# A change to a kernel

A Trainium2 kernel in raw Bass. Each change is traced through the code before it is run; then its result is given, and at the end why.

## The inputs

From the reference program:

~~~python
kernel_name = 'mk_decoder_preln_d4_seqx_r8_5da453'
~~~

The reference program's inputs, by name, type and shape:

~~~text
x: float32 [32, 128, 128]
ctx_1024: float32 [32, 128, 128]
mask_BxS2_ik0: int32 [32, 128]
mask_BxSxS2_fk0: float32 [32, 128, 128]
L0_attn_in_proj_w: float32 [800, 128]
L0_attn_conv_w: float32 [512, 4]
L0_attn_conv_b: float32 [512]
L0_attn_dt_bias: float32 [32]
L0_attn_A_log: float32 [32]
L0_attn_D_skip: float32 [32]
L0_attn_norm_w: float32 [256]
L0_attn_out_proj_w: float32 [128, 256]
L0_attn_ln_w: float32 [128]
L0_attn_ln_b: float32 [128]
L0_xattn_Wq1: float32 [128, 512]
L0_xattn_Wk1: float32 [128, 512]
L0_xattn_Wv1: float32 [128, 512]
L0_xattn_Wk2: float32 [128, 512]
L0_xattn_Wv2: float32 [128, 512]
L0_xattn_Wo: float32 [512, 128]
L0_xattn_bo: float32 [128]
L0_ffn_gate_w: float32 [16, 128]
L0_ffn_gate_bias: float32 [16]
L0_ffn_Wg: float32 [16, 64, 128]
L0_ffn_Wu: float32 [16, 64, 128]
L0_ffn_Wd: float32 [16, 128, 64]
L0_ffn_Ws_g: float32 [128, 128]
L0_ffn_Ws_u: float32 [128, 128]
L0_ffn_Ws_d: float32 [128, 128]
L1_attn_Wc_down: float32 [128, 64]
L1_attn_Wq_up: float32 [64, 128]
L1_attn_Wkv_up: float32 [64, 16]
L1_attn_Wc_proj: float32 [128, 128]
L1_xattn_Wq: float32 [128, 128]
L1_xattn_bq: float32 [128]
L1_xattn_Wk: float32 [128, 128]
L1_xattn_bk: float32 [128]
L1_xattn_Wv: float32 [128, 128]
L1_xattn_bv: float32 [128]
L1_xattn_Wo: float32 [128, 128]
L1_xattn_bo: float32 [128]
L1_ffn_rw1: float32 [128, 128]
L1_ffn_rb1: float32 [128]
L1_ffn_rw2: float32 [128, 8]
L1_ffn_rb2: float32 [8]
L1_ffn_ew1: float32 [8, 128, 256]
L1_ffn_eb1: float32 [8, 256]
L1_ffn_ew2: float32 [8, 256, 128]
L1_ffn_eb2: float32 [8, 128]
L2_attn_wq: float32 [128, 128]
L2_attn_bq: float32 [128]
L2_attn_wk: float32 [128, 128]
L2_attn_bk: float32 [128]
L2_attn_wv: float32 [128, 128]
L2_attn_bv: float32 [128]
L2_xattn_wq: float32 [128, 128]
L2_xattn_wk: float32 [128, 128]
L2_xattn_wv: float32 [128, 128]
L2_xattn_fc_w: float32 [128, 128]
L2_xattn_fc_b: float32 [128]
L2_xattn_rel_table: float32 [511, 16]
L2_ffn_Wr: float32 [128, 8]
L2_ffn_Wu: float32 [7, 128, 512]
L2_ffn_Wg: float32 [7, 128, 512]
L2_ffn_Wd: float32 [7, 512, 128]
L2_ffn_Wu_s: float32 [128, 512]
L2_ffn_Wg_s: float32 [128, 512]
L2_ffn_Wd_s: float32 [512, 128]
L3_attn_key_param: float32 [1, 32, 128]
L3_attn_Wq: float32 [128, 128]
L3_attn_bq: float32 [128]
L3_attn_Wk: float32 [128, 128]
L3_attn_bk: float32 [128]
L3_attn_Wv: float32 [128, 128]
L3_attn_bv: float32 [128]
L3_attn_Wo: float32 [128, 128]
L3_attn_bo: float32 [128]
L3_xattn_Wout: float32 [128, 128]
L3_xattn_bout: float32 [128]
L3_ffn_weight_q: int8 [128, 128]
L3_ffn_weight_scale: float32 [128]
L3_ffn_bias: float32 [128]
~~~

## The kernel

This version passes the check below. Parts that the changes do not touch are left out, as marked.

~~~python
import concourse.bass as bass
import concourse.mybir as mybir
import numpy as np
from contextlib import ExitStack
F32 = mybir.dt.float32
BF16 = mybir.dt.bfloat16
ALU = mybir.AluOpType
ACT = mybir.ActivationFunctionType
AX = mybir.AxisListType
NB = 32
T = 128
D = 128
GROUP = 4
NG = NB // GROUP
BANK = 512
# ... lines 16 to 26 left out
    def sbuf(self, name, shape, dtype=F32):
        return self.ctx.enter_context(self.nc.sbuf_tensor(f"{self.name}_{name}", shape, dtype, side=self.side))
    def psum(self, name, shape, dtype=F32):
        return self.ctx.enter_context(self.nc.psum_tensor(f"{self.name}_{name}", shape, dtype))
    def sem(self, name):
        handle = self.nc.alloc_semaphore(f"{self.name}_{name}")
        self.sems.append(handle)
        return handle
# ... lines 35 to 40 left out
        self.eng, self.sem, self.n, self.base = eng, sem, 0, 0
    def then(self, ins):
        self.n += 1
        ins.then_inc(self.sem, 1)
        self.eng.wait_ge(self.sem, self.base + self.n)
def groups(eng, order, body, n=NG):
    body(0, True)
    if order is not None:
        per, order.n = order.n, 0
# ... lines 50 to 54 left out
def pipelined(eng, order, start, body, per=None):
    start()
    before = order.n if order is not None else 0
# ... lines 58 to 68 left out
        order.base, order.n = base + (NG // 2 - 1) * 2 * per, 0
    body(NG - 1, 1, True)
def bcast(ap, shape, axis):
    return ap.unsqueeze(axis).broadcast_to(shape)
def layernorm_stats(nc, dve, order, x, i, stats, moments, pad, count=GROUP):
    for u in range(count):
        last = nc.vector.bn_stats(stats[:, u, :], x[:, i * count + u, :])
# ... lines 76 to 78 left out
        last = nc.vector.bn_aggr(moments[:, u, :], stats[:, u, :])
# ... lines 80 to 86 left out
        last = nc.vector.tensor_scalar(h[:, u, :], x[:, i * count + u, :], moments[:, u, 0:1], rstd[:, u:u + 1],
                                       ALU.subtract, ALU.mult)
    return last
HEADS = 16
HD = D // HEADS
HALF = HEADS // 2
UNITS = 2 * GROUP
QUAD = 32
OWN = 4 * (4 * QUAD + HD)
def attention16_biased(nc, name, x, const, w, at, ctx_t):
    scale = float(HD) ** -0.5
    UNITS16 = 2 * NB
    with ExitStack() as ctx:
        L = Layer(nc, ctx, name, at.side)
# ... lines 101 to 106 left out
        q_t = L.sbuf("q_t", [D, 2, GROUP * T])
# ... lines 108 to 112 left out
        bias = L.sbuf("bias", [T, HEADS, T])
# ... lines 114 to 118 left out
        update = L.sbuf("update", [T, GROUP, D])
# ... lines 120 to 126 left out
        normed = L.sem("normed")
# ... lines 128 to 148 left out
        TURN_H, QUERIES, KEYS, VALUES, PROJECT = 1, 2, 3, 4, 6
# ... lines 150 to 167 left out
                        last = nc.tensor.transpose(p_misc[:, u * T:(u + 1) * T], h[:, u, :], const["ident"][:, :])
# ... lines 169 to 188 left out
                def scores(g):
                    s, half = divmod(g, 2)
                    j, u = divmod(s, GROUP)
                    pe.wait_ge(spread_ready, s + 1)
                    if g >= 2:
                        pe.wait_ge(taken, g - 1)
                    for k in range(2):
                        strip = slice(QUAD * (2 * half + k), QUAD * (2 * half + k + 1))
                        last = nc.tensor.matmul(p_score[g % 2][:, k, :, :], q_t[strip, j % 2, u * T:(u + 1) * T],
                                                spread[strip, s % 4, :, :], start=True, stop=True)
                    last.then_inc(scored, 1)
# ... lines 200 to 401 left out
def attention16_turned(nc, name, x, const, w, at, ctx_t=None, latent=False, causal=False, key_mask=False,
                       qkv_bias=False, out_bias=False):
    scale = float(HD) ** -0.5
    with ExitStack() as ctx:
        L = Layer(nc, ctx, name, at.side)
# ... lines 407 to 413 left out
        q_t = L.sbuf("q_t", [D, 2, GROUP * T])
# ... lines 415 to 427 left out
        update = L.sbuf("update", [T, GROUP, D])
        scaled_bq = L.sbuf("scaled_bq", [D, 1])
# ... lines 430 to 445 left out
        normed = L.sem("normed")
# ... lines 447 to 457 left out
        reduced = L.sem("reduced")
# ... lines 459 to 476 left out
        TURN_H, LATENT, QUERIES, KEYS, VALUES, PROJECT = 1, 2, 3, 4, 5, 7
        with nc.Block() as block:
# ... lines 479 to 497 left out
                        last = nc.tensor.transpose(p_misc[:, u * T:(u + 1) * T], h[:, u, :], const["ident"][:, :])
# ... lines 499 to 526 left out
                def scores(b):
                    q = b // GROUP % 2
                    pe.wait_ge(spread_k_ready, b + 1)
                    if b >= 1:
                        pe.wait_ge(top_t_ready, b)
                    if b >= 2:
                        pe.wait_ge(expd, 2 * b - 3)
                    for i in range(4):
                        out, row = score_buffer(b, i // 2)[:, i % 2, :, :], slice(QUAD * i, QUAD * i + 1)
                        if causal:
                            nc.tensor.matmul(out, ident_b[:, :], bcast(causal_b[:, :], [T, 4, T], 1), start=True, stop=False)
                        if key_mask:
                            nc.tensor.matmul(out, ones_b[row, :], bcast(mask_f[row, q, tokens(b)], [1, 4, T], 1),
                                             start=True, stop=False)
                    for i in range(4):
                        nc.tensor.matmul(score_buffer(b, i // 2)[:, i % 2, :, :], q_t[strip_of(i), q, tokens(b)],
                                         spread_k[strip_of(i), b % 2, :, :], start=not masks, stop=True).then_inc(scored, 1)
# ... lines 544 to 616 left out
            def _(act):
# ... lines 618 to 641 left out
                def exponentials(b):
                    if b >= 2:
                        act.wait_ge(weighed, b - 1)
                    for half in range(2):
                        act.wait_ge(shifted, 4 * b + 2 * half + 2)
                        bias = {"bias": mask_col[:, b:b + 1]} if key_mask else {}
# ... lines 648 to 719 left out
                    nc.vector.tensor_copy(ident_b[:, :], const["ident"][:, :])
# ... lines 721 to 788 left out
def attention8(nc, name, x, const, w, at, ctx_t):
    HEADS8, HD8, KEYS, BLOCKS = 8, 64, 2 * T, 4
    PER = 3 * BLOCKS
    with ExitStack() as ctx:
        L = Layer(nc, ctx, name, at.side)
# ... lines 794 to 800 left out
        q_t = L.sbuf("q_t", [T, 2, BLOCKS, GROUP * T])
        keys = L.sbuf("keys", [T, 2, BLOCKS, GROUP, KEYS])
# ... lines 803 to 809 left out
        update = L.sbuf("update", [T, D])
# ... lines 811 to 818 left out
        normed = L.sem("normed")
# ... lines 820 to 859 left out
        with nc.Block() as block:
# ... lines 861 to 869 left out
            def _(pe):
# ... lines 871 to 880 left out
                        last = nc.tensor.transpose(out[:, u * T:(u + 1) * T], h[:, u, :], const["ident"][:, :])
# ... lines 882 to 896 left out
                def scores(g):
                    s, half = divmod(g, 2)
                    j, u = divmod(s, GROUP)
                    pe.wait_ge(evicted, slot["qk", j, 5 + 6 * half] + 1)
                    if g >= 2:
                        pe.wait_ge(expd, g - 1)
                    for b in (2 * half, 2 * half + 1):
                        for odd in range(2):
                            rows = slice(HD8 * odd, HD8 * (odd + 1))
                            last = nc.tensor.matmul(p_score[g % 2][:, odd, b % 2 * KEYS:(b % 2 + 1) * KEYS],
                                                    q_t[rows, j % 2, b, u * T:(u + 1) * T], keys[rows, j % 2, b, u, :],
                                                    start=True, stop=True)
                    last.then_inc(scored, 1)
# ... lines 910 to 1114 left out
def experts(nc, name, x, const, w, at, kind):
# ... lines 1116 to 1121 left out
    PAIRS, ROWS = NG // 2, 2 * GROUP
# ... lines 1123 to 1126 left out
    with ExitStack() as ctx:
        L = Layer(nc, ctx, name, at.side)
# ... lines 1129 to 1164 left out
        normed = L.sem("normed")
# ... lines 1166 to 1195 left out
        with nc.Block() as block:
# ... lines 1197 to 1200 left out
            def _(pe):
# ... lines 1202 to 1208 left out
                        last = nc.tensor.transpose(p_misc[:, u * T:(u + 1) * T], h[:, g % 2, u, :], const["ident"][:, :])
# ... lines 1210 to 1216 left out
                def route_logits(j):
# ... lines 1218 to 1220 left out
                    for n in range(2):
                        source = h_t[:, (2 * j + n) % 4, :] if gated else r1[:, n, :]
                        for u in range(GROUP):
                            row = n * GROUP + u
# ... lines 1225 to 1227 left out
                def turn_weights(g):
# ... lines 1229 to 1233 left out
                    for u in range(GROUP):
                        row = g % 2 * GROUP + u
# ... lines 1236 to 1320 left out
            def _(act):
# ... lines 1322 to 1354 left out
                for k in range(NS):
# ... lines 1356 to 1359 left out
                    bias = {} if gated else {"bias": w["eb1"][:, k % steps:k % steps + 1]}
# ... lines 1361 to 1380 left out
            def _(dve):
# ... lines 1382 to 1388 left out
                flat = lambda t: t[:, :, :].rearrange("p u g -> p (u g)")
# ... lines 1390 to 1551 left out
def experts_attention(nc, name, x, const, w, at):
# ... lines 1553 to 1556 left out
    PAIRS, ROWS = NG // 2, 2 * GROUP
    NS = NG * steps
    when = dict(out_before=1, turn=(2, 4), r1=(6, 8), logits=10, route=(12, 14, 16, 19), out=18, weights=(23, 25))
    scale = float(D) ** -0.5
    BASE = [2 * steps * (g // 2) + (when["out"] + 1, 2 * steps + when["out_before"] + 1)[g % 2] for g in range(NG)]
    END = BASE[NG - 1] + 15
    def group_at(k, off):
        return BASE.index(k - off) if k - off in BASE else None
    with ExitStack() as ctx:
        L = Layer(nc, ctx, name, at.side)
# ... lines 1567 to 1601 left out
        q_t = L.sbuf("q_t", [D, GROUP * T])
# ... lines 1603 to 1611 left out
        normed = L.sem("normed")
# ... lines 1613 to 1652 left out
        with nc.Block() as block:
# ... lines 1654 to 1657 left out
            def _(pe):
# ... lines 1659 to 1665 left out
                        last = nc.tensor.transpose(p_misc[:, u * T:(u + 1) * T], h[:, g % 2, u, :], const["ident"][:, :])
# ... lines 1667 to 1673 left out
                def route_logits(j):
                    pe.wait_ge(h_t_ready, 2 * j + 2)
                    pe.wait_ge(r1_ready, 2 * j + 2)
                    for n in range(2):
                        source = r1[:, n, :]
                        for u in range(GROUP):
                            row = n * GROUP + u
# ... lines 1681 to 1683 left out
                def turn_weights(g):
# ... lines 1685 to 1689 left out
                    for u in range(GROUP):
                        row = g % 2 * GROUP + u
# ... lines 1692 to 1729 left out
                        last = nc.tensor.transpose(p_att[0][:, u * T:(u + 1) * T], a_h[:, u, :], const["ident"][:, :])
# ... lines 1731 to 1751 left out
                        last = nc.tensor.transpose(p_att[1][:, u * T:(u + 1) * T], probs[:, u, :], const["ident"][:, :])
# ... lines 1753 to 1820 left out
            def _(act):
# ... lines 1822 to 1843 left out
                def att_copy_queries_keys(g):
# ... lines 1845 to 1847 left out
                    nc.scalar.activation(k_t[:, :], p_att[0][:, :], ACT.Identity, bias=w["bk"][:, 0:1]).then_inc(k_ready, 1)
                def att_exponent(g):
                    act.wait_ge(shifted, g + 1)
                    nc.scalar.activation(probs[:, :, :], probs[:, :, :], ACT.Exp, scale=scale).then_inc(expd, 1)
# ... lines 1852 to 1870 left out
                for k in range(NS):
# ... lines 1872 to 1875 left out
                    nc.scalar.activation(act_out[:, k % 4, :], p_gate[k % 2][:, :], ACT.Silu,
                                         bias=w["eb1"][:, k % steps:k % steps + 1]).then_inc(acted, 1)
# ... lines 1878 to 1899 left out
            def _(dve):
# ... lines 1901 to 1906 left out
                def route_top(j, part):
                    if part == 0:
# ... lines 1909 to 1913 left out
                        nc.vector.tensor_tensor(left[:, :, :], raw[:, :, :], bcast(best[:, :, 0], [T, ROWS, n_exp], 2),
                                                ALU.subtract).then_inc(logits_read, 1)
# ... lines 1916 to 1948 left out
                def norm_apply(g):
                    dve.wait_ge(rstd_ready, g + 1)
                    layernorm_apply(nc, x, g, moments[:, g % 2, :, :], rstd[:, g % 2, :], h[:, g % 2, :, :])\
                        .then_inc(normed, 1)
                def add_h(g):
                    dve.wait_ge(normed, g + 1)
# ... lines 1955 to 1974 left out
                def att_shift(g):
                    dve.wait_ge(scored, g + 1)
                    order.then(nc.vector.tensor_reduce(top[:, :], by_token(p_att[0][:, :]), AX.X, ALU.max))
                    nc.vector.tensor_tensor(probs[:, :, :], by_token(p_att[0][:, :]), bcast(top[:, :], [T, GROUP, T], 2),
                                            ALU.subtract).then_inc(shifted, 1)
# ... lines 1980 to 2061 left out
def experts_routed(nc, name, x, const, w, at):
# ... lines 2063 to 2066 left out
    ROWS = TILES * T + NB * T
# ... lines 2068 to 2072 left out
    with ExitStack() as ctx:
        L = Layer(nc, ctx, name, at.side)
# ... lines 2075 to 2124 left out
        normed = L.sem("normed")
# ... lines 2126 to 2155 left out
        with nc.Block() as block:
# ... lines 2157 to 2176 left out
            def _(pe):
                pe.wait_ge(at.loaded, at.count)
                pe.wait_ge(setup, 2)
                def turn_h(j):
                    pe.wait_ge(normed, j + 1)
# ... lines 2182 to 2184 left out
                        last = nc.tensor.transpose(p_turn[j % 2][:, u * T:(u + 1) * T], h[:, j * GROUP + u, :], const["ident"][:, :])
# ... lines 2186 to 2222 left out
                        last = nc.tensor.transpose(p_turn[1][:, u * T:(u + 1) * T], out_t[:, u * T:(u + 1) * T], const["ident"][:, :])
# ... lines 2224 to 2242 left out
                def turn_tile(t):
# ... lines 2244 to 2248 left out
                    nc.tensor.transpose(p_turn[0][:, 0:T], tile_h[:, t % LOADS, :], const["ident"][:, :]).then_inc(tile_turned, 1)
# ... lines 2250 to 2345 left out
            def _(dve):
# ... lines 2347 to 2349 left out
                nc.vector.tensor_copy(before_b[:, :], w["before"][:, :])
# ... lines 2351 to 2358 left out
                def norm_apply(j):
                    dve.wait_ge(rstd_ready, j + 1)
                    layernorm_apply(nc, x, j, moments[:, j, :, :], rstd[:, j, :], h[:, j * GROUP:(j + 1) * GROUP, :])\
                        .then_inc(normed, 1)
# ... lines 2363 to 2490 left out
def state_space(nc, name, x, const, w, at):
    NH, P8, NC = 32, 8, 4
    QH = 8
    QUAD = 32
# ... lines 2495 to 2497 left out
    TAPS = 4
    TILE = 64
    with ExitStack() as ctx:
        L = Layer(nc, ctx, name, at.side)
# ... lines 2502 to 2535 left out
        ones = L.sbuf("ones", [T, 2])
# ... lines 2537 to 2545 left out
        normed = L.sem("normed")
# ... lines 2547 to 2585 left out
        def group_at(g, step):
            i, off = divmod(g - step, NU)
            return i if off == 0 and 0 <= i < NG else None
# ... lines 2589 to 2592 left out
        with nc.Block() as block:
# ... lines 2594 to 2597 left out
            def _(pe):
# ... lines 2599 to 2603 left out
                def turn_h(k):
                    pe.wait_ge(normed, k + 1)
                    out = ring(slot_of(TURNED, k))
                    for u in range(GROUP):
                        last = nc.tensor.transpose(out[:, 0, u * T:(u + 1) * T], h[:, u, :], const["ident"][:, :])
# ... lines 2609 to 2732 left out
            def _(act):
# ... lines 2734 to 2739 left out
                def norm_apply(k):
# ... lines 2741 to 2744 left out
                    for u in range(GROUP):
                        last = nc.scalar.activation(h[:, u, :], x[:, k * GROUP + u, :], ACT.Identity, bias=offset[:, u:u + 1],
                                                    scale=rstd[:, u:u + 1])
                    last.then_inc(normed, 1)
                def apply_output(i):
                    act.wait_ge(o_offset_ready, i + 1)
                    for u in range(GROUP):
                        last = nc.scalar.activation(o[:, u, :], o[:, u, :], ACT.Identity, bias=o_offset[:, u:u + 1],
                                                    scale=o_rstd[:, u:u + 1])
                    last.then_inc(o_ready, 1)
                def pad_block(k, c):
# ... lines 2756 to 2761 left out
                    nc.scalar.activation(conv[:, k % 2, c, :, :], source, ACT.Identity, bias=w["conv_b"][:, c:c + 1],
                                         scale=w["conv_w"][:, c, TAPS - 1:TAPS]).then_inc(evicted, 1)
                def time_exp(k):
                    act.wait_ge(dt_in, k + 1)
                    nc.scalar.activation(dt_raw[:, :, :], dt_raw[:, :, :], ACT.Exp, scale=-1.0).then_inc(dt_exp, 1)
# ... lines 2767 to 2810 left out
            def _(dve):
# ... lines 2812 to 2823 left out
                        nc.vector.tensor_scalar(skip[:, b, :], const["ident"][:, :], w["d_skip"][:, b:b + 1], None, ALU.mult)
# ... lines 2825 to 2832 left out
                def norm_offset(k):
                    dve.wait_ge(rstd_ready, k + 1)
                    if k >= 1:
                        dve.wait_ge(normed, k)
# ... lines 2837 to 2954 left out
            def _(pool):
# ... lines 2956 to 2958 left out
                def add_h(k):
                    pool.wait_ge(normed, k + 1)
# ... lines 2961 to 2978 left out
                def norm_scale(k):
                    if k >= 1:
                        pool.wait_ge(normed, k)
# ... lines 2982 to 3014 left out
def sparse_cross_quantized(nc, name, x, const, w, at, aps):
    S = 32
    ROWS = GROUP * HEADS
    LI = 16
    MAGIC = 12582912.0
    scale = float(HD) ** -0.5
    cross_scale = 1.0 / 32.0
    with ExitStack() as ctx:
        L = Layer(nc, ctx, name, at.side)
        stats = [L.sbuf(f"stats{n}", [T, GROUP, 6]) for n in range(3)]
        moments = [L.sbuf(f"moments{n}", [T, GROUP, 2]) for n in range(3)]
        pad = [L.sbuf(f"pad{n}", [T, 1]) for n in range(3)]
# ... lines 3027 to 3033 stand in the diff
        keys = L.sbuf("keys", [D, HEADS, S])
# ... lines 3035 to 3042 stand in the diff
        offset = [L.sbuf(f"offset{n}", [T, GROUP]) for n in range(3)]
        a_t = L.sbuf("a_t", [T, 4, GROUP * T])
        o_of = L.sbuf("o_of", [T, 4, LI, S])
# ... lines 3046 to 3055 left out
        ones = L.sbuf("ones", [1, T])
# ... lines 3057 to 3063 left out
        p_hq = L.psum("p_hq", [T, BANK])
        p_out = L.psum("p_out", [T, GROUP, D])
        p_s = [L.psum(f"p_s{n}", [T, BANK]) for n in range(4)]
        p_cross = L.psum("p_cross", [T, BANK])
        p_quant = L.psum("p_quant", [T, BANK])
# ... lines 3069 to 3071 left out
        normed = [L.sem(f"normed{n}") for n in range(3)]
        h_turned = [L.sem(f"h_turned{n}") for n in range(2)]
        h_t_ready = [L.sem(f"h_t_ready{n}") for n in range(2)]
        proj = L.sem("proj")
# ... lines 3076 to 3082 stand in the diff
        turned_out = L.sem("turned_out")
        weighed = L.sem("weighed")
# ... lines 3085 to 3089 left out
        kv_ready = L.sem("kv_ready")
        stepped = L.sem("stepped")
        kept = L.sem("kept")
# ... lines 3093 to 3113 left out
        quant_scaled = L.sem("quant_scaled")
        wq_ready = L.sem("wq_ready")
        added = L.sem("added")
        dve_order = L.sem("dve_order")
        SPARSE, CROSS, QUANT = 0, 1, 2
# ... lines 3119 to 3133 stand in the diff
                return blocks[:, :, 0:p], blocks[:, :, p:2 * p]
            inner = blocks[:, :, k:2 * p - k].rearrange("p b (m e) -> p b m e", e=2 * k)
            return inner[:, :, :, 0:k], inner[:, :, :, k:2 * k]
        def ends(t, p, k):
            return bass.AP(t.tensor, t.offset, [t.ap[0], [2 * p, ROWS * S // (2 * p)], [2 * p - k, 2], [1, k]])
# ... lines 3139 to 3141 left out
        with nc.Block() as block:
# ... lines 3143 to 3164 left out
            def _(pe):
                pe.wait_ge(at.loaded, at.count)
                nc.tensor.matmul(p_hq[:, 0:S], w["wk"][:, :], w["key_t"][:, :], start=True, stop=True)\
                    .then_inc(kv_done, 1)
                pe.wait_ge(kv_ready, 2)
                nc.tensor.matmul(p_hq[:, 0:D], k_rep[:, :, :], w["wv"][:, :], start=True, stop=True).then_inc(kv_done, 1)
# ... lines 3171 to 3176 stand in the diff
                def queries(k):
                    pe.wait_ge(h_t_ready[SPARSE], k + 1)
                    nc.tensor.matmul(p_hq[:, :], w["wq"][:, :], h_t[SPARSE][:, :], start=True, stop=True).then_inc(proj, 1)
                strip = lambda b: slice(32 * b, 32 * b + 32)
# ... lines 3181 to 3198 stand in the diff
                            .then_inc(turned, 1)
                def weigh(k, b):
                    pe.wait_ge(turned_out, 4 * k + b + 1)
                    nc.tensor.matmul(p_s[b][:, :], vals_of[:, b, :], a_t[:, b, :], start=True, stop=True).then_inc(weighed, 1)
# ... lines 3203 to 3214 left out
                        last = nc.tensor.transpose(p_out[:, u, :], y_t[:, u * T:(u + 1) * T], const["ident"][:, :])
                    last.then_inc(out_done, 1)
                def cross_turn_h(k):
                    pe.wait_ge(normed[CROSS], k + 1)
# ... lines 3219 to 3221 left out
                        last = nc.tensor.transpose(p_cross[:, u * T:(u + 1) * T], h[CROSS][:, u, :], const["ident"][:, :])
# ... lines 3223 to 3233 left out
                        last = nc.tensor.transpose(p_cross[:, u * T:(u + 1) * T], probs[:, u, :], const["ident"][:, :])
# ... lines 3235 to 3245 left out
                        last = nc.tensor.transpose(p_cross[:, u * T:(u + 1) * T], att[:, u, :], const["ident"][:, :])
                    last.then_inc(att_turned, 1)
                def cross_output(k):
                    pe.wait_ge(att_t_ready, k + 1)
                    nc.tensor.matmul(p_cross[:, :], ones[:, :], bcast(w["cross_bo"][0:1, :], [1, GROUP, D], 1), start=True, stop=False)
                    for u in range(GROUP):
                        last = nc.tensor.matmul(p_cross[:, u * D:(u + 1) * D], att_t[:, u * T:(u + 1) * T],
                                                w["cross_wo"][:, :], start=False, stop=(u == GROUP - 1))
# ... lines 3254 to 3259 stand in the diff
                        last = nc.tensor.transpose(p_quant[:, u * T:(u + 1) * T], q[:, u, :], const["ident"][:, :])
                    last.then_inc(q_turned, 1)
                def product(k):
# ... lines 3263 to 3265 left out
                    for u in range(GROUP):
                        last = nc.tensor.matmul(p_quant[:, u * D:(u + 1) * D], q8_t[:, u * T:(u + 1) * T], wq8[:, :],
# ... lines 3268 to 3290 stand in the diff
                        cross_scores(k)
                    if (k := group_at(g, IN_CROSS + 7)) is not None:
                        cross_transposes(k)
                    if (k := group_at(g, IN_CROSS + 8)) is not None:
                        cross_values(k)
                    if (k := group_at(g, IN_CROSS + 9)) is not None:
                        turn_att(k)
                    if (k := group_at(g, IN_CROSS + 10)) is not None:
                        cross_output(k)
                    if (k := group_at(g, IN_QUANT + 6)) is not None:
# ... lines 3301 to 3306 stand in the diff
                def norm_apply(layer, k):
                    act.wait_ge(offset_ready[layer], k + 1)
                    if k >= 1:
                        act.wait_ge(rounded if layer == QUANT else h_turned[layer], k)
                    for u in range(GROUP):
# ... lines 3312 to 3317 stand in the diff
                def clip_turned(k, b):
                    act.wait_ge(turned, 4 * k + b + 1)
                    nc.scalar.activation(a_t[:, b, :], p_s[b][:, :], ACT.Relu).then_inc(turned_out, 1)
                def copy_weighed(k, b):
                    act.wait_ge(weighed, 4 * k + b + 1)
                    nc.scalar.copy(o_of[:, b, :, :].rearrange("p l t -> p t l"),
                                   p_s[b][:, :].rearrange("p (t l) -> p t l", l=LI)).then_inc(o_of_ready, 1)
                def copy_projected(k, hb):
                    act.wait_ge(projected, 4 * k + hb + 1)
                    nc.scalar.activation(
                        y_t[:, :].rearrange("p (u b q o) -> p b u q o", u=GROUP, b=4, q=4)[:, :, :, hb, :],
                        p_s[hb][:, 0:T].rearrange("p (b u o) -> p b u o", b=4, u=GROUP),
                        ACT.Identity, bias=w["bo"][:, 0:1]).then_inc(y_t_ready, 1)
                def copy_h(k):
                    act.wait_ge(h_turned[SPARSE], k + 1)
# ... lines 3333 to 3339 stand in the diff
                    nc.scalar.copy(z[:, u * HEADS:(u + 1) * HEADS, :], p_s[u][:, :]).then_inc(z_ready, 1)
                def keep_ends(k, n):
                    m = KEEPS.index(n)
                    half, gap = STEPS[n]
                    src, dst = step_buffers(k, n)
# ... lines 3345 to 3350 stand in the diff
                    nc.scalar.copy(h_t[CROSS][:, :], p_cross[:, :]).then_inc(h_t_ready[CROSS], 1)
                def exponent(k):
# ... lines 3353 to 3355 left out
                    for u in range(GROUP):
                        last = nc.scalar.activation(probs[:, u, :], p_cross[:, u * T:(u + 1) * T], ACT.Exp, bias=minus_top[:, u:u + 1],
                                                    scale=cross_scale, accum_out=total[:, u:u + 1])
# ... lines 3359 to 3373 left out
                def magnitude(k):
                    act.wait_ge(normed[QUANT], k + 1)
                    nc.scalar.activation(mag[:, :, :], h[QUANT][:, :, :], ACT.Abs).then_inc(mag_ready, 1)
                def copy_quant(k):
                    act.wait_ge(q_turned, k + 1)
                    nc.scalar.copy(q8_t[:, :], p_quant[:, :]).then_inc(q8_t_ready, 1)
                def scale_output(k):
# ... lines 3381 to 3383 left out
                    for u in range(GROUP):
                        last = nc.scalar.activation(out8[:, u, :], p_quant[:, u * D:(u + 1) * D], ACT.Copy, scale=scale8[:, u:u + 1])
                    last.then_inc(quant_scaled, 1)
                for g in range(FIRST, END):
# ... lines 3388 to 3401 stand in the diff
                    if (k := group_at(g, BEFORE + 4)) is not None:
                        copy_h(k)
                    if (k := group_at(g, BEFORE + 5)) is not None:
                        copy_queries(k)
                    for u in range(GROUP):
                        if (k := group_at(g, BEFORE + 6 + u // 2)) is not None:
# ... lines 3408 to 3424 left out
                    if (k := group_at(g, IN_QUANT + 7)) is not None:
                        copy_quant(k)
                    if (k := group_at(g, IN_QUANT + 8)) is not None:
                        scale_output(k)
            @block.vector
# ... lines 3430 to 3435 stand in the diff
                    nc.vector.scalar_tensor_tensor(offset[layer][:, :], moments[layer][:, :, 0], -1.0, rstd[layer][:, :],
                                                   ALU.mult, ALU.mult).then_inc(offset_ready[layer], 1)
# ... lines 3438 to 3447 stand in the diff
                    nc.vector.tensor_tensor(keys[:, :, :], bcast(k_t[:, :], [D, HEADS, S], 1),
                                            bcast(const["head_of"][:, :], [D, HEADS, S], 2), ALU.mult)
                    order.then(nc.vector.memset(vals_of[:, :, :], 0.0))
                    dve.wait_ge(kv_done, 2)
                    order.then(nc.vector.tensor_tensor(vals[:, :], p_hq[:, 0:D], w["bv"][:, :], ALU.add))
                    nc.vector.memset(minus_tau[:, :, :, :].rearrange("p u b i -> p (u b i)"), 0.0)
                    for b in range(4):
                        rows = slice(32 * b, 32 * b + 32)
                        nc.vector.tensor_copy(spread[rows, :, :], bcast(const["ident"][rows, 32 * b:32 * b + 4], [32, 4, S], 2))
# ... lines 3457 to 3461 left out
                    last.then_inc(kv_ready, 1)
                def sort(k, n):
                    if n == 0:
# ... lines 3465 to 3470 stand in the diff
                    nc.vector.tensor_tensor(da, a, b, ALU.max)
                    last = nc.vector.tensor_tensor(db, a, b, ALU.min)
# ... lines 3473 to 3492 stand in the diff
                def cross_top(k):
                    dve.wait_ge(cross_scored, k + 1)
                    order.then(nc.vector.tensor_reduce(minus_top[:, :], by_token(p_cross[:, :]), AX.X, ALU.max, negate=True))
# ... lines 3496 to 3518 left out
                def quant_add(k):
                    dve.wait_ge(quant_scaled, k + 1)
# ... lines 3521 to 3525 left out
                for g in range(FIRST, END):
# ... lines 3527 to 3539 stand in the diff
                    if g == FIRST:
# ... lines 3541 to 3543 left out
                    if (k := group_at(g, BEFORE + 2)) is not None:
# ... lines 3545 to 3566 left out
            def _(pool):
                def norm_scale(layer, k):
                    layernorm_rstd(nc, pool, stats_ready[layer], k, const["minus_half"], moments[layer], rstd[layer])\
                        .then_inc(rstd_ready[layer], 1)
# ... lines 3571 to 3596 left out
TABLE = [
# ... lines 3598 to 3625 left out
    (8, "wo", "l3a_wo", 0, False),
    (8, "bq", "l3a_bq", 0, False),
# ... lines 3628 to 3634 stand in the diff
    (1, "wv1", "L0_xattn_Wv1", 0, False),
# ... lines 3636 to 3693 left out
def lay_out(a):
# ... lines 3695 to 3777 left out
    o["mam_less"] = o["mam_less"].reshape(T, 2)
    o["l3a_key"] = c(a["L3_attn_key_param"][0].T)
    for n in "qkv":
        o[f"L3_attn_W{n}"] = a[f"L3_attn_W{n}"]
    by_slot = np.pad(a["L3_attn_Wo"].reshape(16, HD, D).transpose(1, 0, 2), ((0, 32 - HD), (0, 0), (0, 0)))
# ... lines 3783 to 3789 stand in the diff
def claim(nc, aps, ctx, layer, side, const):
    tiles, jobs = {}, []
    for of, key, name, parts, wide in TABLE:
        if of != layer:
# ... lines 3794 to 3813 left out
        const = {}
# ... lines 3815 to 3864 left out
~~~

## The check

Each version is built for the chip and then run in the instruction-level simulator with its race detector on. The run must end, and the outputs must be finite and agree with the reference within bounds. A version can fail by a data race, a semaphore race, a deadlock, NaN or inf, wrong values, a read of memory that it has not written, or a refusal by the build. The simulator fills memory that was never written with NaN and refuses most reads of bytes that still belong to an earlier tile.

## Change 1, to the kernel above

~~~diff
--- before.py
+++ after.py
@@ -3027,7 +3027,7 @@
         rstd = [L.sbuf(f"rstd{n}", [T, GROUP]) for n in range(3)]
         h = [L.sbuf(f"h{n}", [T, GROUP, D]) for n in range(3)]
         h_t = [L.sbuf(f"h_t{n}", [D, GROUP * T]) for n in range(2)]
-        q_t = L.sbuf("q_t", [D, 2, GROUP * T])
+        q_t = L.sbuf("q_t", [D, 3, GROUP * T])
         scaled_bq = L.sbuf("scaled_bq", [D, 1])
         k_t = L.sbuf("k_t", [D, S])
         k_rep = L.sbuf("k_rep", [D, 4, S])
@@ -3035,8 +3035,8 @@
         vals = L.sbuf("vals", [T, D])
         vals_of = L.sbuf("vals_of", [T, 4, T])
         z = L.sbuf("z", [T, ROWS, S])
-        srt = [L.sbuf(f"srt{n}", [T, ROWS, S]) for n in range(2)]
-        starts = L.sbuf("starts", [T, ROWS, S])
+        srt = [L.sbuf(f"srt{n}", [T, ROWS, S]) for n in range(3)]
+        ranked_t = L.sbuf("ranked_t", [T, GROUP, GROUP * T])
         minus_tau = L.sbuf("minus_tau", [T, GROUP, 4, S])
         tau_t = L.sbuf("tau_t", [T, GROUP * T])
         spread = L.sbuf("spread", [T, 4, S])
@@ -3076,7 +3076,11 @@
         q_ready = L.sem("q_ready")
         scored = L.sem("scored")
         z_ready = L.sem("z_ready")
-        tau_ready = L.sem("tau_ready")
+        sorted_ready = L.sem("sorted_ready")
+        ranked_turned = L.sem("ranked_turned")
+        ranked_t_ready = L.sem("ranked_t_ready")
+        averaged = L.sem("averaged")
+        reduced = L.sem("reduced")
         tau_turned = L.sem("tau_turned")
         tau_t_ready = L.sem("tau_t_ready")
         turned = L.sem("turned")
@@ -3119,15 +3123,15 @@
         STEPS = [(p, k) for p in (1, 2, 4, 8, 16) for k in (16, 8, 4, 2, 1) if k <= p]
         KEEPS = [n for n, (p, k) in enumerate(STEPS) if k < p]
         SORTED = len(STEPS)
-        SCAN, INVERSE, TAU = SORTED, SORTED + 1, SORTED + 2
-        PERIOD = TAU + 1
-        BEFORE, BEHIND, IN_CROSS, IN_QUANT = -12, TAU + 1, TAU + 13, TAU + 25
+        PERIOD = SORTED
+        BEFORE, BEHIND, IN_CROSS, IN_QUANT = -16, SORTED + 7, SORTED + 16, SORTED + 32
         FIRST, END = BEFORE, (NG - 1) * PERIOD + IN_QUANT + 10
         def group_at(g, step):
             k, off = divmod(g - step, PERIOD)
             return k if off == 0 and 0 <= k < NG else None
         def step_buffers(k, n):
-            return (srt[(n - 1) % 2][:, :, :] if n else z[:, :, :]), srt[n % 2][:, :, :]
+            m = SORTED * k + n
+            return (srt[(m - 1) % 3][:, :, :] if n else z[:, :, :]), srt[m % 3][:, :, :]
         def pairs(t, p, k):
             blocks = t.rearrange("p r s -> p (r s)").rearrange("p (b e) -> p b e", e=2 * p)
             if k == p:
@@ -3171,6 +3175,8 @@
                 pe.wait_ge(kv_ready, 3)
                 def turn_h(k):
                     pe.wait_ge(normed[SPARSE], k + 1)
+                    if k >= 2:
+                        pe.wait_ge(ranked_t_ready, 4 * (k - 2) + 3)
                     for u in range(GROUP):
                         last = nc.tensor.transpose(p_hq[:, u * T:(u + 1) * T], h[SPARSE][:, u, :], const["ident"][:, :])
                     last.then_inc(h_turned[SPARSE], 1)
@@ -3181,18 +3187,40 @@
                 def scores(k):
                     pe.wait_ge(q_ready, k + 1)
                     for u in range(GROUP):
-                        nc.tensor.matmul(p_s[u][:, :], q_t[:, k % 2, u * T:(u + 1) * T], keys[:, :, :], start=True, stop=True)\
+                        nc.tensor.matmul(p_s[u][:, :], q_t[:, k % 3, u * T:(u + 1) * T], keys[:, :, :], start=True, stop=True)\
                             .then_inc(scored, 1)
+                def turn_ranked(k, u):
+                    if u == 0:
+                        pe.wait_ge(sorted_ready, k + 1)
+                        pe.wait_ge(kept, len(KEEPS) * (k + 1))
+                    if u == 1 and k >= 3:
+                        pe.wait_ge(quant_scaled, k - 2)
+                    if u >= 2:
+                        pe.wait_ge(ranked_t_ready, 4 * k + u - 1)
+                    ranked = step_buffers(k, SORTED - 1)[1]
+                    for b in range(4):
+                        row = u * HEADS + 4 * b
+                        last = nc.tensor.transpose((p_hq, p_quant)[u % 2][:, b * T:(b + 1) * T], ranked[:, row:row + 4, :],
+                                                   const["ident"][:, :])
+                    last.then_inc(ranked_turned, 1)
+                def averages(k, u):
+                    pe.wait_ge(ranked_t_ready, 4 * (k + 1))
+                    if u >= 1:
+                        pe.wait_ge(reduced, 4 * k + u)
+                    for b in range(4):
+                        last = nc.tensor.matmul(p_quant[:, b * T:(b + 1) * T], ranked_t[:, u, b * T:(b + 1) * T],
+                                                w["mean_of"][:, :], start=True, stop=True)
+                    last.then_inc(averaged, 1)
                 def turn_tau(k):
-                    pe.wait_ge(tau_ready, k + 1)
+                    pe.wait_ge(reduced, 4 * (k + 1))
                     for u in range(GROUP):
                         last = nc.tensor.transpose(p_out[:, u, :], minus_tau[:, u, :, :], const["ident"][:, :])
                     last.then_inc(tau_turned, 1)
                 def turned_scores(k):
                     pe.wait_ge(tau_t_ready, k + 1)
-                    pe.wait_ge(z_ready, GROUP * min(k + 2, NG))
+                    pe.wait_ge(z_ready, GROUP * min(k + 3, NG))
                     for b in range(4):
-                        nc.tensor.matmul(p_s[b][:, :], keys[strip(b), 4 * b:4 * b + 4, :], q_t[strip(b), k % 2, :],
+                        nc.tensor.matmul(p_s[b][:, :], keys[strip(b), 4 * b:4 * b + 4, :], q_t[strip(b), k % 3, :],
                                          start=True, stop=False)
                     for b in range(4):
                         nc.tensor.matmul(p_s[b][:, :], spread[strip(b), :, :], tau_t[strip(b), :], start=False, stop=True)\
@@ -3254,6 +3282,7 @@
                     last.then_inc(cross_out, 1)
                 def turn_quant(k):
                     pe.wait_ge(rounded, k + 1)
+                    pe.wait_ge(reduced, 4 * min(k + 3, NG))
                     if k >= 1:
                         pe.wait_ge(quant_scaled, k)
                     for u in range(GROUP):
@@ -3268,23 +3297,26 @@
                                                 start=True, stop=True)
                     last.then_inc(quant_out, 1)
                 for g in range(FIRST, END):
+                    for u in range(GROUP):
+                        if (k := group_at(g, SORTED + u // 2)) is not None:
+                            turn_ranked(k, u)
+                        if (k := group_at(g, SORTED + 2 + u)) is not None:
+                            averages(k, u)
                     if (k := group_at(g, BEHIND)) is not None:
                         turn_tau(k)
                     if (k := group_at(g, BEHIND + 1)) is not None:
                         turned_scores(k)
                     for b in range(4):
-                        if (k := group_at(g, BEHIND + 3 + b)) is not None:
+                        if (k := group_at(g, BEHIND + 3 + b // 2)) is not None:
                             weigh(k, b)
-                    if (k := group_at(g, BEHIND + 8)) is not None:
+                    if (k := group_at(g, BEHIND + 6)) is not None:
                         project(k)
-                    if (k := group_at(g, BEHIND + 10)) is not None:
+                    if (k := group_at(g, BEHIND + 7)) is not None:
                         turn_out(k)
                     if (k := group_at(g, BEFORE + 3)) is not None:
                         turn_h(k)
                     if (k := group_at(g, BEFORE + 4)) is not None:
                         queries(k)
-                    if (k := group_at(g, BEFORE + 5)) is not None:
-                        scores(k)
                     if (k := group_at(g, IN_CROSS + 3)) is not None:
                         cross_turn_h(k)
                     if (k := group_at(g, IN_CROSS + 4)) is not None:
@@ -3301,6 +3333,8 @@
                         turn_quant(k)
                     if (k := group_at(g, IN_QUANT + 7)) is not None:
                         product(k)
+                    if (k := group_at(g, BEFORE + 5)) is not None:
+                        scores(k)
             @block.scalar
             def _(act):
                 act.wait_ge(kv_ready, 3)
@@ -3312,6 +3346,10 @@
                         last = nc.scalar.activation(h[layer][:, u, :], x[:, k * GROUP + u, :], ACT.Identity,
                                                     bias=offset[layer][:, u:u + 1], scale=rstd[layer][:, u:u + 1])
                     last.then_inc(normed[layer], 1)
+                def copy_ranked(k, u):
+                    act.wait_ge(ranked_turned, 4 * k + u + 1)
+                    nc.scalar.activation(ranked_t[:, u, :], (p_hq, p_quant)[u % 2][:, :], ACT.Identity, bias=w["minus_first"][:, 0:1])\
+                        .then_inc(ranked_t_ready, 1)
                 def copy_tau(k):
                     act.wait_ge(tau_turned, k + 1)
                     nc.scalar.copy(tau_t[:, :], p_out[:, :, :]).then_inc(tau_t_ready, 1)
@@ -3333,7 +3371,7 @@
                     nc.scalar.copy(h_t[SPARSE][:, :], p_hq[:, :]).then_inc(h_t_ready[SPARSE], 1)
                 def copy_queries(k):
                     act.wait_ge(proj, k + 1)
-                    nc.scalar.activation(q_t[:, k % 2, :], p_hq[:, :], ACT.Identity, bias=scaled_bq[:, 0:1], scale=scale)\
+                    nc.scalar.activation(q_t[:, k % 3, :], p_hq[:, :], ACT.Identity, bias=scaled_bq[:, 0:1], scale=scale)\
                         .then_inc(q_ready, 1)
                 def copy_scores(k, u):
                     act.wait_ge(scored, GROUP * k + u + 1)
@@ -3345,6 +3383,8 @@
                     act.wait_ge(stepped, len(KEEPS) * k + m + 1)
                     if m >= 1:
                         act.wait_ge(kept, len(KEEPS) * k + m)
+                    elif k >= 1:
+                        act.wait_ge(ranked_turned, 4 * k)
                     nc.scalar.copy(ends(dst, half, gap), ends(src, half, gap)).then_inc(kept, 1)
                 def cross_copy_h(k):
                     act.wait_ge(h_turned[CROSS], k + 1)
@@ -3388,14 +3428,17 @@
                     for n in KEEPS:
                         if (k := group_at(g, n)) is not None:
                             keep_ends(k, n)
+                    for u in range(GROUP):
+                        if (k := group_at(g, SORTED + u // 2)) is not None:
+                            copy_ranked(k, u)
                     if (k := group_at(g, BEHIND + 1)) is not None:
                         copy_tau(k)
                     for b in range(4):
                         if (k := group_at(g, BEHIND + 2 + b // 2)) is not None:
                             clip_turned(k, b)
-                        if (k := group_at(g, BEHIND + 4 + b)) is not None:
+                        if (k := group_at(g, BEHIND + 4 + b // 2)) is not None:
                             copy_weighed(k, b)
-                        if (k := group_at(g, BEHIND + 9 + b // 2)) is not None:
+                        if (k := group_at(g, BEHIND + 7)) is not None:
                             copy_projected(k, b)
                     if (k := group_at(g, BEFORE + 3)) is not None:
                         norm_apply(SPARSE, k)
@@ -3430,6 +3473,8 @@
             def _(dve):
                 order = Order(dve, dve_order)
                 def norm_stats(layer, k):
+                    if k >= 1:
+                        dve.wait_ge(normed[layer], k)
                     layernorm_stats(nc, dve, order, x, k, stats[layer], moments[layer], pad[layer]).then_inc(stats_ready[layer], 1)
                 def norm_offset(layer, k):
                     dve.wait_ge(rstd_ready[layer], k + 1)
@@ -3438,10 +3483,7 @@
                 def constants():
                     dve.wait_ge(at.loaded, at.count)
                     nc.vector.tensor_scalar(scaled_bq[:, :], w["bq"][:, :], scale, None, ALU.mult)
-                    nc.vector.memset(ones[:, :], 1.0)
-                    nc.vector.memset(starts[:, :, :], 1.0).then_inc(kv_ready, 1)
-                    dve.wait_ge(kv_ready, 1)
-                    nc.vector.memset(starts[:, :, 0:1], 0.0)
+                    nc.vector.memset(ones[:, :], 1.0).then_inc(kv_ready, 1)
                     dve.wait_ge(kv_done, 1)
                     order.then(nc.vector.tensor_scalar(k_t[:, :], p_hq[:, 0:S], w["bk"][:, 0:1], None, ALU.add))
                     nc.vector.tensor_copy(k_rep[:, :, :], bcast(k_t[:, :], [D, 4, S], 1)).then_inc(kv_ready, 1)
@@ -3465,6 +3507,10 @@
                         dve.wait_ge(z_ready, GROUP * (k + 1))
                     half, gap = STEPS[n]
                     src, dst = step_buffers(k, n)
+                    if n == 1 and k >= 1:
+                        dve.wait_ge(kept, len(KEEPS) * k)
+                    if n == 2 and k >= 1:
+                        dve.wait_ge(ranked_turned, 4 * k)
                     if n - 1 in KEEPS:
                         dve.wait_ge(kept, len(KEEPS) * k + KEEPS.index(n - 1) + 1)
                     (a, b), (da, db) = pairs(src, half, gap), pairs(dst, half, gap)
@@ -3473,20 +3519,14 @@
                     if n + 1 in KEEPS:
                         last.then_inc(stepped, 1)
                         dve.wait_ge(stepped, len(KEEPS) * k + KEEPS.index(n + 1) + 1)
+                    elif n == SORTED - 1:
+                        last.then_inc(sorted_ready, 1)
                     else:
                         order.then(last)
-                flat = lambda t: t.rearrange("p r s -> p (r s)")
-                sums, ranked = step_buffers(0, SORTED - 1)
-                def scan(k):
-                    dve.wait_ge(kept, len(KEEPS) * (k + 1))
-                    order.then(nc.vector.tensor_tensor_scan(flat(sums), flat(starts[:, :, :]), flat(ranked), 0.0, ALU.mult, ALU.add))
-                def inverse():
-                    order.then(nc.vector.scalar_tensor_tensor(ranked, sums, 1.0, bcast(w["inv"][:, :], [T, ROWS, S], 1),
-                                                              ALU.subtract, ALU.mult))
-                def threshold(k):
-                    nc.vector.tensor_reduce(minus_tau[:, :, :, 0:4].rearrange("p u b i -> p (u b) i"),
-                                            ranked.rearrange("p (n i) e -> p n i e", i=4), AX.X, ALU.max, negate=True).then_inc(tau_ready, 1)
-                    dve.wait_ge(tau_ready, k + 1)
+                def threshold(k, u):
+                    dve.wait_ge(averaged, 4 * k + u + 1)
+                    nc.vector.tensor_reduce(minus_tau[:, u, :, 0:4], p_quant[:, :].rearrange("p (b i e) -> p b i e", b=4, i=4),
+                                            AX.X, ALU.max, negate=True).then_inc(reduced, 1)
                 def add_output(k):
                     dve.wait_ge(out_done, k + 1)
                     order.then(nc.vector.tensor_tensor(rows_of(k), rows_of(k), p_out[:, :, :], ALU.add))
@@ -3527,13 +3567,10 @@
                     for n in range(SORTED):
                         if (k := group_at(g, n)) is not None:
                             sort(k, n)
-                    if (k := group_at(g, SCAN)) is not None:
-                        scan(k)
-                    if (k := group_at(g, INVERSE)) is not None:
-                        inverse()
-                    if (k := group_at(g, TAU)) is not None:
-                        threshold(k)
-                    if (k := group_at(g, BEHIND + 11)) is not None:
+                    for u in range(GROUP):
+                        if (k := group_at(g, SORTED + 3 + u)) is not None:
+                            threshold(k, u)
+                    if (k := group_at(g, BEHIND + 8)) is not None:
                         add_output(k)
                     if (k := group_at(g, BEFORE)) is not None:
                         norm_stats(SPARSE, k)
@@ -3628,7 +3665,8 @@
     (8, "bk", "l3a_bk", 0, False),
     (8, "bv", "l3a_bv", T, True),
     (8, "bo", "l3a_bo", 0, False),
-    (8, "inv", "l3a_inv", T, True),
+    (8, "mean_of", "mean_of", 0, False),
+    (8, "minus_first", "minus_first", 0, False),
     (1, "wq", "L0_xattn_Wq1", 0, False),
     (1, "wk1", "L0_xattn_Wk1", 0, False),
     (1, "wk2", "L0_xattn_Wk2", 0, False),
@@ -3783,7 +3821,9 @@
     o["l3a_wo"] = c(np.tile(by_slot, (4, 1, 1)))
     o["l3a_bq"], o["l3a_bk"] = a["L3_attn_bq"].reshape(D, 1), a["L3_attn_bk"].reshape(D, 1)
     o["l3a_bv"], o["l3a_bo"] = a["L3_attn_bv"].reshape(1, D), a["L3_attn_bo"].reshape(D, 1)
-    o["l3a_inv"] = (1.0 / np.arange(1, 33)).astype(np.float32).reshape(1, 32)
+    rank = np.arange(T) % 32
+    o["mean_of"] = c(np.where((rank[:, None] <= rank) & (np.arange(T)[:, None] // 32 == np.arange(T) // 32), 1.0 / (rank + 1.0), 0.0).astype(np.float32))
+    o["minus_first"] = c(np.where(rank[:, None] == 0, -1.0, 0.0).astype(np.float32))
     return o
 ORDER = tuple(range(9))
 CONST = ("ident", "minus_half", "head_of", "slot_of", "falling4", "falling8", "falling16")
~~~

### Trace

1. Hunks in order.
 - q_t gains a third slot. srt becomes three buffers, starts goes, and ranked_t [T,4,512] arrives.
 - tau_ready goes; sorted_ready, ranked_turned, ranked_t_ready, averaged and reduced arrive.
 - PERIOD becomes SORTED; BEFORE, BEHIND, IN_CROSS and IN_QUANT move. step_buffers uses a ring of three.
 - PE: turn_h gets a wait. scores and turned_scores use k % 3. turn_ranked and averages are new, on p_hq and p_quant. turn_tau waits on reduced, turn_quant gets a reduced wait, and scores moves to the end of the iteration.
 - ACT: copy_ranked is new, keep_ends gets a wait on ranked_turned, and copy_weighed and copy_projected are re-timed.
 - DVE: norm_stats waits on normed, constants loses starts, sort gets waits, and threshold works per u from p_quant.
 - Tables: inv is replaced by mean_of and minus_first.

2. Step numbers. STEPS has 1+2+3+4+5 = 15 entries, so SORTED = PERIOD = 15. KEEPS = [2,4,5,7,8,9,11,12,13,14], ten entries. BEFORE = -16, BEHIND = 22, IN_CROSS = 31, IN_QUANT = 47. Relative to 15k:
 - turn_h -13, queries -12, scores -11, copy_scores -10 and -9
 - turn_ranked 15 and 16, averages 17..20, threshold 18..21
 - turn_tau 22, turned_scores 23, clip 24/25, weigh 25/26, copy_weighed 26/27
 - project 28, copy_projected and turn_out 29, add_output 30

3. Sort ring. m = 15k+n and 15 % 3 = 0, so the destination is srt[n%3]. The final step 14 writes srt[2] from srt[1].
 - Group k+1 step 0 writes srt[0]. Its last readers were step 13 and keep 13. Step 13 was waited through stepped, and step 14 waited for keep 13.
 - Step 1 writes srt[1], which keep 14 may still read; `dve.wait_ge(kept, len(KEEPS) * k)` covers it.
 - Step 2 writes srt[2], which PE transposes; `dve.wait_ge(ranked_turned, 4 * k)` covers it.
 - ACT keep 2 also writes srt[2], and the `elif k >= 1` wait covers that.
 - Step 14 has no self wait, but step 0 reads z and writes srt[0], so they are disjoint. Step 0 then waits on order before step 1 starts, and the VectorE queue is strict FIFO.

4. Is ranked complete when PE reads it? turn_ranked waits `sorted_ready, k + 1` for DVE's middle parts and `kept, 10(k+1)` for ACT's ends. Both writers are covered. sorted_ready sits on the min instruction; the max came just ahead of it in the same FIFO.

5. z has one slot, and copy_scores waits only for scored. copy_scores(k) is issued by ACT at 15k-10. By then ACT has passed keep 2 of group k-1 at 15k-13, which waited for that group's step 1. Step 0, the reader of z, had already finished.

6. p_hq has new users at 15k+15 (u=0) and 15k+16 (u=2).
 - Could turn_ranked(k,0) overwrite queries(k+1), written at 15k+3 and read by ACT at 15k+4? The kept wait needs ACT's keep 14 at 15k+14, later in ACT order, so no.
 - u=2 waits ranked_t_ready 4k+1, the copy of u=0.
 - turn_h(k+2) runs at 15k+17 and waits 4k+3, the copy of u=2.

7. p_quant is used by turn_ranked u=1 at 15k+15.
 - The latest quant group then finished is k-3, with scale_output at 15(k-3)+55 = 15k+10. `quant_scaled, k - 2` counts groups 0..k-3, so k=3 waits for 1.
 - u=3 waits 4k+2. averages u=0 waits 4k+4, so all copies are done. Later averages wait reduced 4k+u.
 - turn_quant(k) at 15k+53 waits reduced 4·min(k+3,8). Group k+2 reduces at 15k+48..51, and k+3 starts at 15k+60. At k=7 the wait is 32, which is the full total.
 So PE never writes this bank beside an ACT or DVE reader, and there is no collision.

8. ranked_t reuse: copy_ranked(k+1,0) waits ranked_turned 4(k+1)+1. That transpose follows averages(k,3) on PE, and the tensor engine page says matmuls complete in program order. minus_tau has the same shape: threshold(k+1,0) waits averaged 4k+5, which comes after turn_tau(k). The zero memset precedes every threshold in the DVE queue.

9. p_s banks. turned_scores(k) at 15k+23 waits z_ready 4·min(k+3,8). scores(k+2) ran at 15k+19 and its copies at 15k+20 and 21, so the count matches. scores(k+3) at 15k+34 waits q_ready, which ACT raises after copy_projected(k) at 29. q_t slot k%3 is rewritten at 15k-11; its last reader was at 15k-22, ordered through proj.

10. p_out: turn_tau(k) at 22 needs add_output(k-1), at 15k+15, to be over. reduced 4(k+1) comes from DVE at 21, behind that add. turn_out(k) needs copy_tau(k) first, and ACT passed it before projecting. Some internal waits of project and turn_out are in lines left out.

11. Does any wait point forward?
 - PE at 15k+16 (u=3) needs ACT's u=1 copy from iteration 15.
 - DVE step 2 at 15k+17 needs PE at 16. ACT keep 2 at 17 needs the same transpose, and DVE step 1.
 - turn_out at 29 needs ACT at 29, which needs PE at 28 and DVE step 13 at 28.
 - scores, now last in its iteration, waits for ACT's copy_queries of the same iteration, fed by PE's queries one iteration earlier.
 - norm_stats(k) waits for norm_apply(k-1), twelve iterations back.
 No cycle appears.

12. Arithmetic. Transposing ranked[:, row:row+4, :] puts 4 heads × 32 ranks on partitions. minus_first adds -1 at rank 0. The matmul with mean_of sums ranks ≤ r within the 32-block and divides by r+1, giving (cumsum-1)/(r+1) as [token, head×rank]. The negated max goes to minus_tau[:, u, :, 0:4], and both sides are [T,4,4]. This equals the old scan minus 1 times inv. mean_of is [128,128] and minus_first is [128,1], both fp32; the bias is a legal per-partition pointer. Each matmul or transpose has 128 columns in a 512-column bank, with start=True and no accumulation across them.

13. constants: kv_ready still reaches 1, 2, 3, now with ones at 1. The removed wait guarded only starts. PE's printed setup matmuls write p_hq only, so p_quant is free at first use.

14. Stages. add_output at 30 precedes cross norm_stats, presumably at 31 (its line is left out), and is followed by an order wait. Cross spans about 11 steps and quant 10, both inside a 15-step period. END keeps its +10 margin. SBUF grows by about 10.4 KiB; the total cannot be formed.

15. Weighing. No printed line gives a fault. The riskiest new access is turn_ranked writing p_quant beside the quantized layer; `pe.wait_ge(quant_scaled, k - 2)` and `pe.wait_ge(reduced, 4 * min(k + 3, NG))` close it in both directions. What remains is unseen cross and quant lines under the shorter period, and space. A pass is forecast.

Verdict before the run: it passes the check (chance of passing: 84 in 100).

### Result

The version passed the check. It also gave the right result on a Trainium2 chip.

## Why change 1 passed

A near version failed with a data race:

~~~text
RaceCondition: Single-core race (core 0)
WRITE(l9_rstd0) without proper synchronization with prior op READ(l9_rstd0) which is Activation instruction #2262, but this WRITE is only synchronized with Activation instructions through #2261.
Prior Instruction I-32135 : ACT Activation wait:S[l9_offset_ready0]>=1 out=[dt.float32@l9_h0_set:[[512, 128], [1, 128]]] in=[dt.float32@x_res_set:[[4096, 128], [1, 128]], dt.float32@l9_offset0_set:[[4, 128], [1, 1]], dt.float32@l9_rstd0_set:[[4, 128], [1, 1]], 0] func=ActivationFunctionType.Identity 
[cut]
~~~

From that version to this one:

~~~diff
--- before.py
+++ after.py
@@ -3474,4 +3474,6 @@
                 order = Order(dve, dve_order)
                 def norm_stats(layer, k):
+                    if k >= 1:
+                        dve.wait_ge(normed[layer], k)
                     layernorm_stats(nc, dve, order, x, k, stats[layer], moments[layer], pad[layer]).then_inc(stats_ready[layer], 1)
                 def norm_offset(layer, k):
~~~

The closest break is the reuse of `rstd`. Pool's `norm_scale` rewrites it after waiting on `stats_ready`, while ACT's `norm_apply` reads it as `scale=rstd[layer][:, u:u + 1]`.

Before the change, `norm_stats(SPARSE, k+1)` stood at 18k+6 on DVE. That was behind sort step 0 at 18k, whose `dve.wait_ge(z_ready, GROUP * (k + 1))` already implied `norm_apply(k)`. With `PERIOD = SORTED` and `BEFORE` at -16 it stands at 15k-1, ahead of sort step 0 at 15k, so that wait no longer gives the order. For k >= 1 the `kept` waits in the sort of group k-1 still imply `norm_apply(k)`, because ACT issues it at 15k-13, before keep 4 at 15k-11. For k = 0 no earlier group is being sorted, so the order is gone, and group 0 is the one in the message. The new `dve.wait_ge(normed[layer], k)` restores it: normed, then `stats_ready`, then Pool's write.

The near version lacks exactly those two lines. Its message names a WRITE of `l9_rstd0` against an ACT Activation that reads it, with `wait:S[l9_offset_ready0]>=1`, so group 0. The write is ordered only through Activation #2261, not #2262. The writing instruction is cut off; it is likely Pool's for group 1.

The deciding rule comes from the message and the code: a buffer may be rewritten only after a wait that covers its last reader on another engine. The architecture page agrees that engines synchronise only through semaphores.

The trace in hindsight. The pass was reached, but the place nearest to failing was left out of the weighing. Step 11 meets the added wait only as a possible deadlock ("twelve iterations back", which recounts as 15k-16 against 15k-28). It never asks what the wait protects, and step 15 ranks `p_quant` as riskiest. The recounts of the srt ring, the `p_hq` and `p_quant` waits and the roughly 10.4 KiB growth hold. Steps 10 and 14 rested partly on left-out lines. The result settles the doubts about space and about the unseen cross and quant lines under the shorter period.

To carry over. When a software pipeline's period or stage offsets change, recheck each single-slot buffer handed between engines, `rstd` here, for a reuse that was ordered only because a later stage's wait stood earlier on the signalling engine's queue.
